# A change to a kernel

A Trainium2 kernel in raw Bass for eight cores. Each change is traced through the code before it is run; then its result is given, and at the end why.

## The inputs

From the reference program:

~~~python
kernel_name = 'mk_seq_preln_d1_jaxref_2048_45414f'
def setup_inputs(seed: int = 0):
    np.random.seed(seed)
    _w = jnp.asarray
    def _L0_attn_setup():
        import jax, jax.numpy as jnp
        import numpy as np
        ROPE_THETA = 10000.0
        def rope(t, rot_dim):
            S = t.shape[-2]
            half = rot_dim // 2
            inv_freq = 1.0 / ROPE_THETA ** (jnp.arange(0, rot_dim, 2, dtype=jnp.float32) / rot_dim)
            freqs = jnp.arange(S, dtype=jnp.float32)[:, None] * inv_freq[None, :]
            freqs = jnp.repeat(freqs, 2, axis=-1)
            cos, sin = (jnp.cos(freqs), jnp.sin(freqs))
            t_rot, t_pass = (t[..., :rot_dim], t[..., rot_dim:])
            x = t_rot.reshape(*t_rot.shape[:-1], half, 2)
            rh = jnp.stack([-x[..., 1], x[..., 0]], axis=-1).reshape(t_rot.shape)
            t_rot = t_rot * cos + rh * sin
            return jnp.concatenate([t_rot, t_pass], axis=-1)
        def feature_map(x):
            norm = jnp.sqrt(jnp.sum(x * x, axis=-1, keepdims=True))
            return x / jnp.maximum(norm, 1e-12)
        key = jax.random.key(seed)
        kx, kwi, kwo = jax.random.split(key, 3)
        B, S, D = (8, 4096, 2048)
        scale = 0.02
        return {'X': jax.random.normal(kx, (B, S, D), dtype=jnp.float32), 'W_in': jax.random.normal(kwi, (3 * D, D), dtype=jnp.float32) * scale, 'b_in': jnp.zeros((3 * D,), dtype=jnp.float32), 'W_out': jax.random.normal(kwo, (D, D), dtype=jnp.float32) * scale, 'b_out': jnp.zeros((D,), dtype=jnp.float32)}
    _L0_attn_in = _L0_attn_setup()
    def _L0_ffn_setup():
        import jax, jax.numpy as jnp
        import numpy as np
        B, S, D, E, TOPK = (4, 2048, 2048, 8, 2)
        key = jax.random.key(seed)
        k1, k2, k3 = jax.random.split(key, 3)
        x = jax.random.normal(k1, (B, S, D), dtype=jnp.float32)
        gate_w = jax.random.normal(k2, (E, D), dtype=jnp.float32) * 0.02
        expert_w = jax.random.normal(k3, (E, D, D), dtype=jnp.float32) / np.sqrt(D)
        expert_b = jnp.zeros((E, D), dtype=jnp.float32)
        return {'x': x, 'gate_w': gate_w, 'expert_w': expert_w, 'expert_b': expert_b}
    _L0_ffn_in = _L0_ffn_setup()
    _d = {
        "L0_attn_X": _L0_attn_in["X"],
        "L0_attn_W_in": _L0_attn_in["W_in"],
        "L0_attn_b_in": _L0_attn_in["b_in"],
        "L0_attn_W_out": _L0_attn_in["W_out"],
        "L0_attn_b_out": _L0_attn_in["b_out"],
        "L0_ffn_gate_w": _L0_ffn_in["gate_w"],
        "L0_ffn_expert_w": _L0_ffn_in["expert_w"],
        "L0_ffn_expert_b": _L0_ffn_in["expert_b"],
    }
    _x0 = _d["L0_attn_X"]
    _d["L0_attn_X"] = jax.random.normal(jax.random.fold_in(jax.random.key(seed), 1), (4, 2048, 2048), dtype=_x0.dtype)
    del _x0
    return _d
~~~

## The kernel

This version passes the check below. Parts that the changes do not touch are left out, as marked.

~~~python
import numpy as np
import ml_dtypes
import concourse.bass as bass
import concourse.mybir as mybir
from concourse.bass_utils import run_bass_kernel_spmd
F32 = mybir.dt.float32
BF16 = mybir.dt.bfloat16
U32 = mybir.dt.uint32
I32 = mybir.dt.int32
U8 = mybir.dt.uint8
AF = mybir.ActivationFunctionType
ALU = mybir.AluOpType
AXX = mybir.AxisListType.X
N_CORES = 8
LN_EPS = 1.0e-5
NORM_EPS = 1.0e-12
D = 2048
T = 2048
TO = 1024
ND = 16
NE = 8
NTA = T // 128
NTO = TO // 128
CH = 512
NR = 10
NB = 5
LAG = 6
NPB = 8
NS = 23
WC = [416, 416, 416, 416, 384]
CO = [0, 416, 832, 1248, 1664]
NC = len(WC)
RS = 16 * 416 * 2
EARLY = [2, 5, 8, 11, 14, 17]
LATE = [7, 15, 17, 18, 19, 20, 21, 22]
CAST_FROM = [4, 6, 3, 3, 3]
CAST = [(c, e) for c in range(NC) for e in range(CAST_FROM[c], NE)]
PIECES = [(c, e, h) for c, e in CAST for h in range(2)]
NSTG = 4
NG = 4
KORD = [0, 4, 1, 5, 2, 6, 3, 7, 8, 9, 10, 11, 12, 13, 14, 15]
G_K, G_V, G_Q, G_O, G_E = 0, 64, 128, 160, 192
def buf(e):
    return (e + 4) % 8
def k_group(o_pos, c):
    return c * 8 + o_pos if o_pos < 8 else 32 + (o_pos - 8) * 4 + c
class Program:
    def __init__(self):
        self.nc = bass.Bass("TRN2", target_bir_lowering=False, dynamic_dma_scratch_size=4096)
    def sb(self, name, shape, dtype, offset):
        return self.nc.alloc_sbuf_tensor_at(name, shape, dtype, offset=offset)
    def declare(self):
        nc = self.nc
        def inp(name, shape, dt=F32):
            return nc.dram_tensor(name, shape, dt, kind="ExternalInput").ap()
        self.x_all = inp("x_all", [T, D])
        self.cosT = inp("cosT", [4, 128, 4, CH], BF16)
        self.sinT = inp("sinT", [4, 128, 4, CH], BF16)
        self.w_k = inp("w_k", [ND, 128, D])
        self.w_v = inp("w_v", [ND, 128, D])
# ... lines 61 to 65 left out
        self.e_w = [inp(f"e_w{c}", [NE, 128, ND * WC[c]]) for c in range(NC)]
        self.e_b = inp("e_b", [NE, D])
        self.y = nc.dram_tensor("y", [TO, D], F32, kind="ExternalOutput").ap()
        K = 1024
        B = (nc.sbuf_base + 63) // 64 * 64
# ... lines 71 to 77 left out
        self.wr = [sb(f"wr{i}", [128, ND, 128], BF16, B + (128 + 4 * i) * K) for i in range(NR)]
# ... lines 79 to 92 left out
        def slot(j):
            return B + (4 * j if j < 18 else 180 + 4 * (j - 18)) * K
# ... lines 95 to 97 left out
        E = B + 200 * K
        self.oh = sb("oh", [128, 2 * NTO, 128], BF16, E)
        self.stg = [sb(f"stg{i}", [128, 416], F32, E + 1664 * i) for i in range(NSTG)]
        Z = E + 1664 * NSTG
        GAP = B + 72 * K
# ... lines 103 to 106 left out
        EB = Z + 3 * 3328
# ... lines 108 to 110 left out
        def pack(o, end, items):
            for name, shape, dt in items:
                n = int(np.prod(shape[1:])) * (2 if dt == BF16 else 4)
                self.small[name] = sb(name, shape, dt, o)
                o += (n + 31) // 32 * 32
            assert o <= end, o - end
# ... lines 117 to 149 left out
        self.x1a = nc.dram_tensor("x1a", [NC - 1, TO, 416], F32).ap()
        self.x1b = nc.dram_tensor("x1b", [TO, 384], F32).ap()
        self.x2d = nc.dram_tensor("x2d", [TO, D], BF16).ap()
        self.yd = [nc.dram_tensor(f"yd{c}", [2 * TO, WC[c]], F32).ap() for c in range(NC)]
        self.e_wb = [nc.dram_tensor(f"e_wb{c}", [n, 128, ND * WC[c]], BF16).ap() for c, n in enumerate(NE - a for a in CAST_FROM)]
        self.ps = [nc.alloc_psum_tensor(f"ps{i}", [128, 512], F32) for i in range(NB)]
        self.ptr = [nc.alloc_psum_tensor(f"ptr{i}", [128, 512], F32) for i in range(2)]
        self.psm = nc.alloc_psum_tensor("psm", [128, 512], F32)
        def sem(n):
            return nc.alloc_semaphore(n)
        self.d_x = [sem(f"d_x{i}") for i in range(3)]
        self.d_tab = [sem(f"d_tab{i}") for i in range(2)]
        self.d_w = [sem(f"d_w{i}") for i in range(NR)]
# ... lines 163 to 168 left out
        self.d_xg = [sem(f"d_xg{i}") for i in range(NS)]
# ... lines 170 to 180 left out
        self.d_out = sem("d_out")
        for n in ("iota", "ident", "stat", "std", "nm", "xln", "tr", "tre", "mm", "kev", "rope",
                  "sq", "add", "ss", "nrm", "vp", "avec", "qev", "qr", "xi", "xev",
                  "stat2", "std2", "nm2", "xln2", "xln2b", "tr2", "tre2", "tre2b", "lg", "lgc", "msk", "pp", "rw", "oh", "hot", "ix",
                  "idx", "tab", "wid", "tr3", "trea", "treb", "dst", "yev",
                  "dif", "wgt", "hotg", "gx", "gs", "eh", "opr", "cmb", "fout", "foutp"):
            self.small["s_" + n] = sem("s_" + n)
    def S(self, n):
        return self.small["s_" + n]
    def x_slot(self, t):
        return t if t < 5 else (t - 5) % 3
    def x_read(self, t):
        if t < 3:
            return self.d_x[t], 16
        if t < 5:
            return self.d_xi[t - 3], 16
        return self.d_x[(t - 5) % 3], 16 * ((t - 5) // 3 + 2)
    def wbuf(self, i, c):
        return self.ring[:, RS * i:RS * i + ND * WC[c] * 2].bitcast(BF16)
    def ps_tr(self, i):
        return self.ptr[i][:, :].bitcast(BF16)
    def landed(self, c, e):
        return 16 * (5 + (1 if e < 4 else 0) + c * (2 if e < len(EARLY) else 1))
    def stage(self, n):
        return self.stg0[n % 8] if n < NS else self.stg[(n - NS) % NSTG]
    def stored(self, n):
        return self.d_y0[n % 8] if n < NS else self.d_y[(n - NS) % NSTG]
    def bank(self, n):
        if n < NS:
            return self.ps[(G_E + n) % NB]
        return [*self.ptr, self.psm, *self.ps][(n - NS) % 8]
    def bank_free(self, te, G):
        p = G - NB
        if p < 0:
            return
        if p < G_V:
            te.wait_ge(self.S("kev"), p + 1)
        elif p < G_Q:
            te.wait_ge(self.S("vp"), p - G_V + 1)
        elif p < G_O:
            te.wait_ge(self.S("qev"), p - G_Q + 1)
        elif p < G_E:
            te.wait_ge(self.S("xev"), p - G_O + 1)
        else:
            te.wait_ge(self.S("yev"), p - G_E + 1)
    def pe(self, te):
        S = self.S
        sm = self.small
        def transpose_tile(t):
            te.wait_ge(S("xln"), t + 1)
            for b in range(2):
                n = 2 * t + b
                if n >= 2:
                    te.wait_ge(S("tre"), n - 1)
                for i in range(8):
                    dc = b * 8 + i
                    tr = te.transpose(self.ps_tr(b)[:, i * 128:(i + 1) * 128],
                                      self.xln[t % 2][:, dc * 128:(dc + 1) * 128],
                                      sm["ident"][:, :])
                tr.then_inc(S("tr"), 1)
        def proj(G, seq, c):
            ps = self.ps[G % NB]
            te.wait_ge(self.d_w[seq % NR], 16 * (seq // NR + 1))
            self.bank_free(te, G)
            xh = self.xlnT[c // 2]
            lo = (c % 2) * CH
            for dc in range(ND):
                mm = te.matmul(ps[:, :], self.wr[seq % NR][:, dc, :], xh[:, dc, lo:lo + CH],
                               start=(dc == 0), stop=(dc == ND - 1))
            mm.then_inc(S("mm"), 1)
        te.wait_ge(S("ident"), 1)
        for t in range(4):
            transpose_tile(t)
        for c in range(4):
            te.wait_ge(S("tre"), 8 * (c + 1))
            for j in range(8):
                proj(k_group(j, c), j, c)
                if j % 2 == 1 and c < 3:
                    transpose_tile(4 * (c + 1) + j // 2)
        for j in range(8, 16):
            for c in range(4):
                proj(k_group(j, c), j, c)
        for o in range(16):
            for c in range(4):
                proj(G_V + o * 4 + c, 16 + o, c)
                if o == 0 and c in (1, 3):
                    for cc in (c - 1, c):
                        if cc == 0:
# ... lines 269 to 277 left out
        def o_group(i):
            t, q = i // 4, i % 4
            G = G_O + i
            ps = self.ps[G % NB]
            if i == 0:
                te.wait_ge(S("qr"), 8)
                te.wait_ge(S("qev"), 32)
            if t == 0:
                te.wait_ge(self.d_wo[q], 16)
            self.bank_free(te, G)
            for dc in range(ND):
                mm = te.matmul(ps[:, :], self.yT[:, dc, t * 128:(t + 1) * 128],
                               self.wo[q][:, dc, :], start=(dc == 0), stop=(dc == ND - 1))
            mm.then_inc(S("mm"), 1)
        def transpose2(t):
            te.wait_ge(S("xln2"), t + 1)
            for b in range(2):
                if t == NTO - 1 and b == 1:
                    te.wait_ge(S("xln2b"), 1)
                n = 2 * t + b
                if n >= 2:
                    te.wait_ge(S("tre2"), n - 1)
                for i in range(8):
                    dc = b * 8 + i
                    tr = te.transpose(self.ps_tr(b)[:, i * 128:(i + 1) * 128],
                                      self.xln2[t % 2][:, dc * 128:(dc + 1) * 128],
                                      sm["ident"][:, :])
                tr.then_inc(S("tr2"), 1)
        def logits(t):
            if t == 0:
                te.wait_ge(self.d_cst, 16)
            else:
                te.wait_ge(S("lgc"), t)
                te.wait_ge(S("rw"), t)
            te.wait_ge(S("tre2"), 2 * t + (1 if t == NTO - 1 else 2))
            if t == NTO - 1:
                te.wait_ge(S("tre2b"), 1)
            for dc in range(ND):
                mm = te.matmul(self.psm[:, 0:NE], self.x2T[:, dc, :],
                               sm["gw"][:, dc, :], start=(dc == 0), stop=(dc == ND - 1))
            mm.then_inc(S("lg"), 1)
        def prefix(t):
            te.wait_ge(S("msk"), t + 1)
            if t > 0:
                te.wait_ge(S("rw"), t)
            mm = te.matmul(self.psm[:, 16:16 + NE], sm["upper"][:, :], sm["mb"][:, t, :],
                           start=True, stop=(t == 0))
            if t > 0:
                mm = te.matmul(self.psm[:, 16:16 + NE], sm["oneb"][:, :], sm["sb"][:, t, :],
                               start=False, stop=True)
            if t == NTO - 1:
                mm = te.matmul(self.psm[:, 32:32 + NE], sm["oneb"][:, :], sm["sb"][:, NTO, :],
                               start=True, stop=True)
            mm.then_inc(S("pp"), 1)
        for i in range(32):
            o_group(i)
            t = i // 4
            if t >= 2 and i % 4 == 1:
                prefix(t - 2)
            if t >= 1 and i % 4 == 2:
                transpose2(t - 1)
            if t >= 1 and i % 4 == 3:
                logits(t - 1)
        prefix(6)
        transpose2(7)
        logits(7)
        prefix(7)
        te.wait_ge(S("oh"), NTO)
        te.wait_ge(S("hot"), 1)
        for i in range(2 * NTO):
            mm = te.matmul(self.psm[:, 64:64 + 3 * NS], self.oh[:, i, :],
                           sm["hot"][:, i, :, :].rearrange("p a b -> p (a b)"),
                           start=(i == 0), stop=(i == 2 * NTO - 1))
        mm.then_inc(S("ix"), 1)
        RV = bass.RuntimeValue
        at = [te.alloc_register(f"at{j}") for j in range(NS)]
# ... lines 354 to 356 left out
        def transpose3(j):
            te.wait_ge(self.d_xg[j], 16)
            for b in range(2):
                if j > 0:
                    te.wait_ge(S("trea" if b == 0 else "treb"), j)
                for i in range(8):
                    dc = b * 8 + i
                    tr = te.transpose(self.ps_tr(b)[:, i * 128:(i + 1) * 128],
                                      self.xg[j][:, dc * 128:(dc + 1) * 128],
                                      sm["ident"][:, :])
                tr.then_inc(S("tr3"), 1)
        def expert(c, j):
            W = WC[c]
            n = c * NS + j
            ps = self.bank(n)
            if j < 7 or j == 8:
# ... lines 373 to 375 left out
                else:
                    te.wait_ge(self.d_w[buf(e)], self.landed(c, e))
            if c == 0:
                te.wait_ge(S("trea"), j + 1)
# ... lines 380 to 402 left out
            te.matmul(ps[:, 0:W], sm["eh"][0:NE, j:j + 1].to_broadcast([NE, 128]), self.eb[c % 2][:, 0:W],
                      start=False, stop=True).then_inc(S("mm"), 1)
        def gates():
            te.wait_ge(S("hotg"), 1)
            for i in range(2 * NTO):
                mm = te.matmul(self.psm[:, 160:160 + 3 * NS], self.oh[:, i, :],
                               sm["hotg"][:, i, :, :].rearrange("p a b -> p (a b)"),
                               start=(i == 0), stop=(i == 2 * NTO - 1))
            mm.then_inc(S("gx"), 1)
        transpose3(0)
        transpose3(1)
# ... lines 414 to 420 left out
    def act(self, s):
        S = self.S
        sm = self.small
        def apply(t):
            s.wait_ge(S("nm"), t + 1)
            if t >= 2:
                s.wait_ge(S("tr"), 2 * (t - 1))
            s.activation(out=self.xln[t % 2][:, :], in_=self.xs[self.x_slot(t)][:, :], func=AF.Identity,
                         scale=sm["rstd"][:, t:t + 1], bias=sm["negm"][:, t:t + 1]).then_inc(S("xln"), 1)
        def root(t):
            s.wait_ge(S("stat"), t + 1)
            s.activation(out=sm["std"][:, t:t + 1], in_=sm["stat"][:, t, 1:2], func=AF.Sqrt,
                         bias=sm["eps"][:, 0:1]).then_inc(S("std"), 1)
        def untranspose(t):
            h, tt = t // NTO, t % NTO
            for b in range(2):
                s.wait_ge(S("tr"), 2 * t + b + 1)
                s.activation(out=self.xlnT[h][:, 8 * b:8 * b + 8, tt * 128:(tt + 1) * 128],
                             in_=self.ps_tr(b)[:, :].rearrange("p (a b) -> p a b", a=8),
                             func=AF.Copy).then_inc(S("tre"), 1)
        def k_out(o_pos, c):
            G = k_group(o_pos, c)
            o = KORD[o_pos]
            s.wait_ge(S("mm"), G + 1)
            s.activation(out=self.kT[:, o, c * CH:(c + 1) * CH], in_=self.ps[G % NB][:, :],
                         func=AF.Identity, bias=sm["bcol"][:, o:o + 1]).then_inc(S("kev"), 1)
# ... lines 447 to 465 left out
        def square(n):
            if n == 0:
                s.wait_ge(S("rope"), 16)
            if n >= 8:
                s.drain()
            if n >= 2:
                s.wait_ge(S("add"), n - 1)
            s.activation(out=self.sq[n % 2][:, :], in_=self.kT[:, KORD[n], :],
                         func=AF.Square).then_inc(S("sq"), 1)
# ... lines 475 to 487 left out
        for qi in range(16):
            o = KORD[qi]
            for c in range(2):
                G = G_Q + qi * 2 + c
                s.wait_ge(S("mm"), G + 1)
                if qi == 0:
                    s.wait_ge(S("avec"), 1)
# ... lines 495 to 504 left out
        def residual(t):
            if t == 0:
                s.wait_ge(S("opr"), 1)
            s.wait_ge(self.d_xi[t % 4], 16 * (t // 4 + 1 + (t % 4 < 2)))
            s.activation(out=self.x1[t % 4][:, :], in_=self.x1[t % 4][:, :], func=AF.Identity,
                         scale=sm["opr"][:, t:t + 1], bias=sm["negm"][:, t:t + 1]).then_inc(S("xi"), 1)
        def untranspose2(t):
            for b in range(1 if t == NTO - 1 else 2):
                s.wait_ge(S("tr2"), 2 * t + b + 1)
                if b == 0 and t >= 1:
                    s.wait_ge(S("lg"), t)
                s.activation(out=self.x2T[:, 8 * b:8 * b + 8, :],
                             in_=self.ps_tr(b)[:, :].rearrange("p (a b) -> p a b", a=8),
                             func=AF.Copy).then_inc(S("tre2"), 1)
# ... lines 519 to 534 left out
        def untranspose3(j):
            s.wait_ge(S("tr3"), 2 * j + 1)
            s.activation(out=self.xg[j][:, 0:1024], in_=self.ps_tr(0)[:, :],
                         func=AF.Copy).then_inc(S("trea"), 1)
        def y_out(c, j):
            n = c * NS + j
            s.wait_ge(S("mm"), G_E + n + 1)
            if 8 <= n < NS:
                s.wait_ge(self.stored(n), 16 * (n // 8))
# ... lines 544 to 549 left out
            s.activation(out=self.stage(n)[:, 0:WC[c]], in_=self.bank(n)[:, 0:WC[c]],
                         func=AF.Identity, scale=sm["gs"][:, j:j + 1]).then_inc(S("yev"), 1)
        s.wait_ge(S("mm"), G_E)
        def load0(e):
            s.wait_ge(self.d_pc[e], 32)
            s.dma_start(out=self.wbuf(buf(e), 0), in_=self.e_wb[0][NE - 1 - e]).then_inc(self.d_first[e], 16)
        load0(4)
        load0(5)
# ... lines 558 to 576 left out
    def dve(self, v):
        S = self.S
        sm = self.small
# ... lines 580 to 600 left out
        def stats(t):
            xs = self.xs[self.x_slot(t)]
            v.wait_ge(*self.x_read(t))
            v.drain()
            for c in range(4):
                v.bn_stats(out=sm["bn6"][:, 6 * c:6 * c + 6], in_=xs[:, c * 512:(c + 1) * 512])
            v.drain()
            v.bn_aggr(out=sm["stat"][:, t, :], in_=sm["bn6"][:, :]).then_inc(S("stat"), 1)
        def scales(t):
            v.wait_ge(S("std"), t + 1)
            v.reciprocal(out=sm["rstd"][:, t:t + 1], in_=sm["std"][:, t:t + 1])
            v.drain()
            v.scalar_tensor_tensor(out=sm["negm"][:, t:t + 1], in0=sm["stat"][:, t, 0:1], scalar=-1.0,
                                   in1=sm["rstd"][:, t:t + 1], op0=ALU.mult,
                                   op1=ALU.mult).then_inc(S("nm"), 1)
        def rotate(ev, od, out_ev, out_od, tc, ts):
            v.drain()
            v.tensor_mul(out=self.rt[0][:, :], in0=ev, in1=tc)
            v.tensor_mul(out=self.rt[1][:, :], in0=od, in1=ts)
            v.tensor_mul(out=self.rt[2][:, :], in0=od, in1=tc)
            v.tensor_mul(out=self.rt[3][:, :], in0=ev, in1=ts)
            v.drain()
            v.tensor_sub(out=out_ev, in0=self.rt[0][:, :], in1=self.rt[1][:, :])
            return v.tensor_add(out=out_od, in0=self.rt[2][:, :], in1=self.rt[3][:, :])
        def rope_k(c, i):
            v.wait_ge(S("kev"), c * 8 + 2 * i + 2)
            v.wait_ge(self.d_tab[c % 2], 32 * (c // 2 + 1))
            ev = self.kT[:, i, c * CH:(c + 1) * CH]
            od = self.kT[:, 4 + i, c * CH:(c + 1) * CH]
            rotate(ev, od, ev, od, self.tcos[c % 2][:, i, :], self.tsin[c % 2][:, i, :]).then_inc(S("rope"), 1)
# ... lines 631 to 652 left out
        def v_out(n):
            o, c = n // 4, n % 4
            G = G_V + n
            v.wait_ge(S("mm"), G + 1)
            v.scalar_tensor_tensor(out=self.pb[n % NPB][:, :], in0=self.ps[G % NB][:, :],
                                   scalar=sm["bcol"][:, 16 + o:17 + o],
                                   in1=self.kT[:, o, c * CH:(c + 1) * CH],
                                   op0=ALU.add, op1=ALU.mult).then_inc(S("vp"), 1)
        def v_sum(n):
            o, c = n // 4, n % 4
            if n < 4:
                v.wait_ge(S("nrm"), c + 1)
                v.tensor_scalar(out=self.acc[:, c * CH:(c + 1) * CH], in0=self.acc[:, c * CH:(c + 1) * CH],
                                scalar1=NORM_EPS, scalar2=None, op0=ALU.max)
                v.drain()
                v.reciprocal(out=self.acc[:, c * CH:(c + 1) * CH], in_=self.acc[:, c * CH:(c + 1) * CH])
            v.drain()
            v.scalar_tensor_tensor(out=self.junk[:, :], in0=self.pb[n % NPB][:, :], scalar=1.0,
                                   in1=self.acc[:, c * CH:(c + 1) * CH], op0=ALU.mult, op1=ALU.mult,
                                   accum_out=sm["apart"][:, o, c:c + 1])
# ... lines 673 to 695 left out
        def add_bias(t):
            if t == 0:
                v.wait_ge(self.d_bo, 16)
            v.wait_ge(S("xi"), t + 1)
            v.tensor_add(out=self.x1[t % 4][:, :], in0=self.x1[t % 4][:, :], in1=self.bo[:, :])
        def o_out(i):
            t, q = i // 4, i % 4
            G = G_O + i
            v.wait_ge(S("mm"), G + 1)
            v.scalar_tensor_tensor(out=self.x1[t % 4][:, q * 512:(q + 1) * 512], in0=self.ps[G % NB][:, :],
                                   scalar=1.0, in1=self.x1[t % 4][:, q * 512:(q + 1) * 512],
                                   op0=ALU.mult, op1=ALU.add).then_inc(S("xev"), 1)
        def stats2(t, c):
            v.drain()
            v.bn_stats(out=sm["bn6"][:, 6 * c:6 * c + 6], in_=self.x1[t % 4][:, c * 512:(c + 1) * 512])
        def moments2(t):
            v.drain()
            v.bn_aggr(out=sm["st2"][:, t, :], in_=sm["bn6"][:, :]).then_inc(S("stat2"), 1)
        def scales2(t):
            v.wait_ge(S("std2"), t + 1)
            v.reciprocal(out=sm["rstd2"][:, t:t + 1], in_=sm["std2"][:, t:t + 1])
            v.drain()
            v.scalar_tensor_tensor(out=sm["negm2"][:, t:t + 1], in0=sm["st2"][:, t, 0:1], scalar=-1.0,
                                   in1=sm["rstd2"][:, t:t + 1], op0=ALU.mult,
                                   op1=ALU.mult).then_inc(S("nm2"), 1)
        def choose(t):
            v.wait_ge(S("lg"), t + 1)
            v.tensor_copy(out=sm["logit"][:, t, :], in_=self.psm[:, 0:NE]).then_inc(S("lgc"), 1)
            v.drain()
            v.max(out=sm["top"][:, t, :], in_=sm["logit"][:, t, :])
            v.drain()
            v.max_index(out=sm["topi"][:, t, :], in_max=sm["top"][:, t, :], in_values=sm["logit"][:, t, :])
            v.drain()
            v.tensor_copy(out=sm["topf"][:, t, :], in_=sm["topi"][:, t, 0:2])
            v.drain()
            v.tensor_scalar(out=sm["m"][:, 2 * t, :], in0=sm["iota_e"][:, :], scalar1=sm["topf"][:, t, 0:1],
                            scalar2=None, op0=ALU.is_equal)
            v.tensor_scalar(out=sm["m"][:, 2 * t + 1, :], in0=sm["iota_e"][:, :], scalar1=sm["topf"][:, t, 1:2],
                            scalar2=None, op0=ALU.is_equal)
            v.drain()
            v.tensor_add(out=sm["mb"][:, t, :], in0=sm["m"][:, 2 * t, :], in1=sm["m"][:, 2 * t + 1, :])
            v.drain()
            v.tensor_add(out=sm["sb"][:, t + 1, :], in0=sm["sb"][:, t, :],
                         in1=sm["mb"][:, t, :]).then_inc(S("msk"), 1)
        def place(t):
            v.wait_ge(S("pp"), t + 1)
            v.scalar_tensor_tensor(out=sm["junk8"][:, 0, :], in0=self.psm[:, 16:16 + NE], scalar=1.0,
                                   in1=sm["m"][:, 2 * t, :], op0=ALU.mult, op1=ALU.mult,
                                   accum_out=sm["rank"][:, 2 * t:2 * t + 1])
            v.scalar_tensor_tensor(out=sm["junk8"][:, 1, :], in0=self.psm[:, 16:16 + NE], scalar=1.0,
                                   in1=sm["m"][:, 2 * t + 1, :], op0=ALU.mult, op1=ALU.mult,
                                   accum_out=sm["rank"][:, 2 * t + 1:2 * t + 2]).then_inc(S("rw"), 1)
            v.drain()
            v.tensor_tensor(out=sm["ge"][:, :, :],
                            in0=sm["rank"][:, 2 * t:2 * t + 2].unsqueeze(2).to_broadcast([128, 2, 7]),
                            in1=sm["thr"][:, 1:NE].unsqueeze(1).to_broadcast([128, 2, 7]), op=ALU.is_ge)
            v.drain()
            v.tensor_reduce(out=sm["hi"][:, 2 * t:2 * t + 2], in_=sm["ge"][:, :, :], axis=AXX, op=ALU.add)
            v.drain()
            v.scalar_tensor_tensor(out=sm["lo"][:, 2 * t:2 * t + 2], in0=sm["hi"][:, 2 * t:2 * t + 2], scalar=-128.0,
                                   in1=sm["rank"][:, 2 * t:2 * t + 2], op0=ALU.mult, op1=ALU.add)
            v.drain()
            for k in range(2):
                o = v.tensor_scalar(out=self.oh[:, 2 * t + k, :], in0=sm["iota_f"][:, :],
                                    scalar1=sm["lo"][:, 2 * t + k:2 * t + k + 1], scalar2=None,
                                    op0=ALU.is_equal)
            o.then_inc(S("oh"), 1)
        add_bias(0)
        for t in range(NTO):
            v.drain()
            for q in range(4):
                o_out(4 * t + q)
                if q > 0:
                    stats2(t, q - 1)
                if q == 2 and t >= 2:
                    place(t - 2)
            stats2(t, 3)
            moments2(t)
            if t + 1 < NTO:
                add_bias(t + 1)
            scales2(t)
            if t == NTO - 1:
                v.drain()
                v.wait_ge(self.d_sx[t % 2], 16 * (t // 2))
                v.tensor_scalar(out=self.xln2[t % 2][:, 1024:D], in0=self.x1[t % 4][:, 1024:D],
                                scalar1=sm["rstd2"][:, t:t + 1], scalar2=sm["negm2"][:, t:t + 1],
                                op0=ALU.mult, op1=ALU.add).then_inc(S("xln2b"), 1)
            if t >= 1:
                choose(t - 1)
        place(6)
        v.wait_ge(S("tr2"), 2 * NTO)
        v.wait_ge(S("lg"), NTO - 1)
        v.tensor_copy(out=self.x2T[:, 8:16, :], in_=self.ps_tr(1)[:, :].rearrange("p (a b) -> p a b", a=8)
                      ).then_inc(S("tre2b"), 1)
        choose(7)
        EX = [128, NS, NE]
        HT = [128, 2 * NTO, NS]
        t = NTO - 1
# ... lines 794 to 811 left out
        v.tensor_tensor(out=sm["te"][:, :, :], in0=sm["low"][:, :, :],
                        in1=sm["til"][:, :].unsqueeze(1).to_broadcast([128, 2 * NE, NE]), op=ALU.mult)
        v.scalar_tensor_tensor(out=sm["lo"][:, 2 * t:2 * t + 2], in0=sm["hi"][:, 2 * t:2 * t + 2], scalar=-128.0,
                               in1=sm["rank"][:, 2 * t:2 * t + 2], op0=ALU.mult, op1=ALU.add)
# ... lines 816 to 839 left out
        v.drain()
        v.tensor_reduce(out=sm["ej"][:, :], in_=sm["cmp"][:, :, :], axis=AXX, op=ALU.add)
        v.wait_ge(S("ix"), 1)
        v.tensor_copy(out=sm["map"][:, :, :].rearrange("p a b -> p (a b)"), in_=self.psm[:, 64:64 + 3 * NS])
        v.drain()
        v.scalar_tensor_tensor(out=sm["dst0"][:, :], in0=sm["map"][:, 2, :], scalar=128.0, in1=sm["map"][:, 1, :],
                               op0=ALU.mult, op1=ALU.add)
        v.drain()
        v.tensor_scalar(out=sm["wrap"][:, :], in0=sm["dst0"][:, :], scalar1=1024.0, scalar2=-1024.0,
                        op0=ALU.is_ge, op1=ALU.mult)
        v.drain()
        v.tensor_add(out=sm["idx"][:, :], in0=sm["dst0"][:, :], in1=sm["wrap"][:, :]).then_inc(S("idx"), 1)
        v.tensor_scalar(out=sm["cj"][:, :], in0=sm["ej"][:, :], scalar1=float(NE - 1), scalar2=None, op0=ALU.min)
        v.tensor_scalar(out=sm["inv"][:, :], in0=sm["map"][:, 0, :], scalar1=-16384.0, scalar2=16384.0,
                        op0=ALU.mult, op1=ALU.add)
        v.drain()
        v.tensor_scalar(out=sm["st"][:, :], in0=sm["cj"][:, :], scalar1=4.0, scalar2=-8.0 * RS,
                        op0=ALU.is_ge, op1=ALU.mult)
        v.tensor_scalar(out=sm["cj"][:, :], in0=sm["cj"][:, :], scalar1=float(RS), scalar2=float(self.RB + 4 * RS),
                        op0=ALU.mult, op1=ALU.add)
        v.drain()
        v.tensor_add(out=sm["tab"][:, 0:NS], in0=sm["cj"][:, :], in1=sm["st"][:, :]).then_inc(S("tab"), 1)
        v.tensor_add(out=sm["dst"][:, :], in0=sm["dst0"][:, :], in1=sm["inv"][:, :]).then_inc(S("dst"), 1)
        v.tensor_tensor(out=sm["skip"][:, 0, :], in0=sm["se"][:, NE:2 * NE], in1=sm["early"][:, :], op=ALU.is_gt)
        v.tensor_tensor(out=sm["skip"][:, 1, :], in0=sm["se"][:, NE:2 * NE], in1=sm["early"][:, :], op=ALU.is_le)
        v.drain()
        for k in range(2):
            o = v.scalar_tensor_tensor(out=sm["wid"][:, k, :], in0=sm["skip"][:, k, :], scalar=4096.0,
                                       in1=sm["wrow"][:, :], op0=ALU.mult, op1=ALU.add)
        o.then_inc(S("wid"), 1)
        v.tensor_sub(out=sm["dif"][:, :, 0:1], in0=sm["top"][:, :, 0:1], in1=sm["top"][:, :, 1:2])
        v.tensor_sub(out=sm["dif"][:, :, 1:2], in0=sm["top"][:, :, 1:2],
# ... lines 872 to 890 left out
        def untranspose3(j):
            v.wait_ge(S("tr3"), 2 * j + 2)
            v.tensor_copy(out=self.xg[j][:, 1024:2048], in_=self.ps_tr(1)[:, :]).then_inc(S("treb"), 1)
# ... lines 894 to 903 left out
        def combine(m):
            W = WC[m // NG]
            xc = self.xc[m % 2][:, :, :].rearrange("p a b -> p (a b)")[:, 0:2 * W]
            y0 = self.y0[:, :, :].rearrange("p a b -> p (a b)")[:, 0:2 * W]
            y1 = self.y1[:, :, :].rearrange("p a b -> p (a b)")[:, 0:2 * W]
            v.wait_ge(self.d_xc[m % 2], 16 * (m // 2 + 1))
            v.wait_ge(self.d_yl, 32 * (m + 1))
            v.tensor_add(out=xc, in0=xc, in1=y0)
            v.drain()
            v.tensor_add(out=xc, in0=xc, in1=y1).then_inc(S("cmb"), 1)
# ... lines 914 to 922 left out
    def pool(self, g):
        S = self.S
        sm = self.small
# ... lines 926 to 931 left out
        g.iota(sm["thr"][:, :], [[128, NE]], channel_multiplier=0, allow_small_or_imprecise_dtypes=True)
        g.iota(sm["iota_p"][:, :], [[1, 1]], channel_multiplier=1,
               allow_small_or_imprecise_dtypes=True).then_inc(S("iota"), 1)
        def done_with(seq):
            if seq < 16:
                return k_group(seq, 3) + 1
            if seq < 32:
                return G_V + (seq - 16) * 4 + 4
            return G_Q + (seq - 32) * 2 + 2
        left = list(PIECES)
        def piece():
            c, e, h = left.pop(0)
            n = ND * WC[c] // 2
            g.dma_start(out=self.e_wb[c][NE - 1 - e, :, h * n:(h + 1) * n],
                        in_=self.e_w[c][NE - 1 - e, :, h * n:(h + 1) * n]).then_inc(self.d_pc[e], 16)
        for seq in range(48):
            if seq < 3:
                g.wait_ge(*self.x_read(seq + 1))
            if seq >= NR:
                g.wait_ge(S("mm"), done_with(seq - NR))
            if seq < 16:
                src = self.w_k[KORD[seq]]
            elif seq < 32:
                src = self.w_v[seq - 16]
            else:
                src = self.w_q[KORD[seq - 32]]
            g.dma_start(out=self.wr[seq % NR][:, :, :].rearrange("p a b -> p (a b)"),
                        in_=src).then_inc(self.d_w[seq % NR], 16)
            if seq == NR - 1:
                g.dma_start(out=sm["gw"][:, :, :].rearrange("p a b -> p (a b)"),
                            in_=self.g_w).then_inc(self.d_cst, 16)
                for t in (11, 15):
                    g.wait_ge(*self.x_read(t))
                    for _ in range(4):
                        piece()
            if 18 <= seq < 42:
                piece()
            if seq in (18, 22, 26, 28, 30, 32):
                piece()
            if seq in (29, 33, 37, 41):
                n = (seq - 29) // 4
                g.wait_ge(S("vp"), 16 * (n + 1))
                g.dma_start(out=self.wo[n][:, :, :].rearrange("p a b -> p (a b)"),
                            in_=self.w_o[n]).then_inc(self.d_wo[n], 16)
        lim_y = g.to_reg(2 * TO - 1)
        lim_w = g.to_reg(NE * 128 - 1)
        def load0(e):
            g.dma_start(out=self.wbuf(buf(e), 0), in_=self.e_w[0][NE - 1 - e]).then_inc(self.d_w[buf(e)], 16)
        def load(c, e, late):
            if (c, e) in CAST:
                src = self.e_wb[c]
                g.wait_ge(self.d_pc[e], 32 * sum((i, e) in CAST for i in range(c + 1)))
            else:
                src = self.e_w[c]
            if late and e < len(EARLY):
                g.wait_ge(self.d_w[buf(e)], self.landed(c, e) - 16)
            g.indirect_dma_start(out=self.wbuf(buf(e), c), out_offset=None, in_=src.rearrange("e p f -> (e p) f"),
                                 in_offset=bass.IndirectOffsetOnAxis(ap=sm["wid"][:, late, e:e + 1], axis=0),
                                 bounds_check=lim_w, oob_is_err=False).then_inc(self.d_w[buf(e)], 16)
        g.wait_ge(S("mm"), G_O)
        g.wait_ge(S("qr"), 8)
        for i in range(4):
            g.wait_ge(self.d_xi[i], 16 * (1 + (i < 2)))
        for e in range(4):
            load0(e)
        while left:
            piece()
        for i in range(4):
            g.wait_ge(self.d_x1[i], 64)
        for i in range(2):
            g.wait_ge(self.d_sx[i], 64)
        def load_bias(c):
            g.dma_start(out=self.eb[c % 2][:, 0:WC[c]],
                        in_=self.e_b[:, CO[c]:CO[c] + WC[c]]).then_inc(self.d_eb[c % 2], 16)
        g.wait_ge(S("hot"), 1)
        load_bias(0)
        load_bias(1)
        g.wait_ge(S("idx"), 1)
        def gather(j):
            g.indirect_dma_start(out=self.xg[j][:, :], out_offset=None, in_=self.x2d,
                                 in_offset=bass.IndirectOffsetOnAxis(ap=sm["idx"][:, j:j + 1], axis=0)
                                 ).then_inc(self.d_xg[j], 16)
        for j in range(8):
            gather(j)
        g.wait_ge(S("dst"), 1)
        g.wait_ge(S("wid"), 1)
        for c in range(NC):
            for j in range(NS):
                n = c * NS + j
                g.wait_ge(S("yev"), n + 1)
                g.indirect_dma_start(out=self.yd[c], out_offset=bass.IndirectOffsetOnAxis(ap=sm["dst"][:, j:j + 1], axis=0),
                                     in_=self.stage(n)[:, 0:WC[c]], in_offset=None,
                                     bounds_check=lim_y, oob_is_err=False).then_inc(self.stored(n), 16)
                if c == 0 and j + 8 < NS:
                    gather(j + 8)
                if c < NC - 1:
                    if j in EARLY:
                        load(c + 1, EARLY.index(j), 0)
                    if j in LATE:
                        load(c + 1, LATE.index(j), 1)
                if j == 0 and 1 <= c < NC - 1:
                    load_bias(c + 1)
        fin = self.fin[2]
# ... lines 1035 to 1040 left out
    def sp(self, s):
        S = self.S
        sm = self.small
        def table(c):
            k = c % 2
            s.dma_start(out=self.tcos[k][:, :, :], in_=self.cosT[c]).then_inc(self.d_tab[k], 16)
            s.dma_start(out=self.tsin[k][:, :, :], in_=self.sinT[c]).then_inc(self.d_tab[k], 16)
        for t in range(NTA):
# ... lines 1049 to 1054 left out
            s.dma_start(out=self.xs[self.x_slot(t)][:, :],
                        in_=self.x_all[t * 128:(t + 1) * 128, :]).then_inc(self.x_read(t)[0], 16)
            if t == 1:
                s.dma_start(out=sm["bcol"][:, :], in_=self.b_col).then_inc(self.d_bc, 16)
# ... lines 1059 to 1069 left out
        for k in range(2):
            s.dma_start(out=self.tcos[k][:, :, :], in_=self.cosT[k]).then_inc(self.d_tab[k], 16)
            s.dma_start(out=self.tsin[k][:, :, :], in_=self.sinT[k]).then_inc(self.d_tab[k], 16)
        s.wait_ge(S("mm"), G_O)
        s.wait_ge(S("qr"), 8)
        def x_in(t):
            s.dma_start(out=self.x1[t % 4][:, :],
                        in_=self.x_all[t * 128:(t + 1) * 128, :]).then_inc(self.d_xi[t % 4], 16)
# ... lines 1078 to 1095 left out
        def pairs(a, g):
            return a[g * 256:(g + 1) * 256, :].rearrange("(p i) w -> p (i w)", i=2)
        def flat(b, c):
            return b[:, :, :].rearrange("p i w -> p (i w)")[:, 0:2 * WC[c]]
        def out_rows(c, g):
            return self.y[g * 256:(g + 1) * 256, CO[c]:CO[c] + WC[c]].rearrange("(p i) w -> p i w", i=2)
        def all_rows(c):
            if c == 0:
                for k in range(8):
                    s.wait_ge(self.d_y0[k], 16 * ((NS - k + 7) // 8))
            else:
                for k in range(NSTG):
                    s.wait_ge(self.d_y[k], 16 * ((c * NS - k + NSTG - 1) // NSTG))
        def xc_in(m):
            c, g = m // NG, m % NG
            s.dma_start(out=flat(self.xc[m % 2], c), in_=pairs(self.x1a[c], g)).then_inc(self.d_xc[m % 2], 16)
        def y_in(m):
            c, g = m // NG, m % NG
            if g == 0:
                all_rows(c)
            for k, y in enumerate((self.y0, self.y1)):
                s.dma_start(out=flat(y, c),
                            in_=pairs(self.yd[c][k * TO:(k + 1) * TO, :], g)).then_inc(self.d_yl, 16)
        def xc_out(m):
            c, g = m // NG, m % NG
            s.dma_start(out=out_rows(c, g), in_=self.xc[m % 2][:, :, :]).then_inc(self.d_cs[m % 2], 16)
        M = (NC - 1) * NG
# ... lines 1123 to 1138 left out
        c = NC - 1
        s.wait_ge(S("mm"), G_E + c * NS + 9)
        for g in range(NG):
            s.dma_start(out=flat(self.fin[g][0], c), in_=pairs(self.x1b, g)).then_inc(self.d_fx, 16)
        all_rows(c)
        for g in range(NG):
            s.dma_start(out=flat(self.fin[g][1], c),
                        in_=pairs(self.yd[c][0:TO, :], g)).then_inc(self.d_fy[g], 16)
        for g in range(NG):
            if g == 2:
# ... lines 1149 to 1155 left out
    def build(self):
        self.declare()
        with self.nc.Block() as blk:
            blk.tensor(self.pe)
            blk.scalar(self.act)
            blk.vector(self.dve)
            blk.gpsimd(self.pool)
            blk.sync(self.sp)
        return self.nc
# ... lines 1165 to 1167 left out
    def by_tile(w):
        return np.ascontiguousarray(
            w[perm].reshape(ND, 128, ND, 128).transpose(0, 3, 2, 1).reshape(ND, 128, D))
    def by_chunk(w):
        return np.ascontiguousarray(
            w.reshape(ND, 128, 4, 512).transpose(2, 1, 0, 3).reshape(4, 128, ND * 512))
    def by_width(w, c):
        return np.ascontiguousarray(
            w.reshape(ND, 128, D)[:, :, CO[c]:CO[c] + WC[c]].transpose(1, 0, 2).reshape(128, ND * WC[c]))
    b3 = b_in.reshape(3, D)[:, perm].reshape(3, ND, 128)
    b_col = np.ascontiguousarray(np.concatenate([b3[1], b3[2], b3[0]], axis=0).T)
    inv = 1.0 / (10000.0 ** (np.arange(0, rot, 2, dtype=np.float64) / rot))
    ang = inv[:, None] * np.arange(T, dtype=np.float64)[None, :]
    def table(f):
        a = f(ang).astype(ml_dtypes.bfloat16)
        return a.reshape(4, 128, 4, CH).transpose(2, 1, 0, 3)
# ... lines 1184 to 1190 left out
def kernel(L0_attn_X, L0_attn_W_in, L0_attn_b_in, L0_attn_W_out, L0_attn_b_out,
           L0_ffn_gate_w, L0_ffn_expert_w, L0_ffn_expert_b):
    X = np.asarray(L0_attn_X, dtype=np.float32)
# ... lines 1194 to 1213 left out
~~~

## The check

Each version is built for the chip and then run in the instruction-level simulator with its race detector on. The run must end, and the outputs must be finite and agree with the reference within bounds. A version can fail by a data race, a semaphore race, a deadlock, NaN or inf, wrong values, a read of memory that it has not written, or a refusal by the build. The simulator fills memory that was never written with NaN and refuses most reads of bytes that still belong to an earlier tile.

## Change 1, to the kernel above

~~~diff
--- before.py
+++ after.py
@@ -33,13 +33,21 @@
 RS = 16 * 416 * 2
 EARLY = [2, 5, 8, 11, 14, 17]
 LATE = [7, 15, 17, 18, 19, 20, 21, 22]
-CAST_FROM = [4, 6, 3, 3, 3]
+CAST_FROM = [4, 4, 4, 4, 3]
 CAST = [(c, e) for c in range(NC) for e in range(CAST_FROM[c], NE)]
 PIECES = [(c, e, h) for c, e in CAST for h in range(2)]
 NSTG = 4
 NG = 4
 KORD = [0, 4, 1, 5, 2, 6, 3, 7, 8, 9, 10, 11, 12, 13, 14, 15]
 G_K, G_V, G_Q, G_O, G_E = 0, 64, 128, 160, 192
+def w_buf(seq):
+    return seq % NR if seq < 40 else 7 + (seq - 40) % 3
+def w_count(seq):
+    return sum(w_buf(i) == w_buf(seq) for i in range(seq + 1))
+def w_total(i):
+    return sum(w_buf(seq) == i for seq in range(48))
+def w_last(i, seq):
+    return max(k for k in range(seq) if w_buf(k) == i)
 def buf(e):
     return (e + 4) % 8
 def k_group(o_pos, c):
@@ -200,7 +208,7 @@
     def ps_tr(self, i):
         return self.ptr[i][:, :].bitcast(BF16)
     def landed(self, c, e):
-        return 16 * (5 + (1 if e < 4 else 0) + c * (2 if e < len(EARLY) else 1))
+        return 16 * (w_total(buf(e)) + (1 if e < 4 else 0) + c * (2 if e < len(EARLY) else 1))
     def stage(self, n):
         return self.stg0[n % 8] if n < NS else self.stg[(n - NS) % NSTG]
     def stored(self, n):
@@ -240,12 +248,12 @@
                 tr.then_inc(S("tr"), 1)
         def proj(G, seq, c):
             ps = self.ps[G % NB]
-            te.wait_ge(self.d_w[seq % NR], 16 * (seq // NR + 1))
+            te.wait_ge(self.d_w[w_buf(seq)], 16 * w_count(seq))
             self.bank_free(te, G)
             xh = self.xlnT[c // 2]
             lo = (c % 2) * CH
             for dc in range(ND):
-                mm = te.matmul(ps[:, :], self.wr[seq % NR][:, dc, :], xh[:, dc, lo:lo + CH],
+                mm = te.matmul(ps[:, :], self.wr[w_buf(seq)][:, dc, :], xh[:, dc, lo:lo + CH],
                                start=(dc == 0), stop=(dc == ND - 1))
             mm.then_inc(S("mm"), 1)
         te.wait_ge(S("ident"), 1)
@@ -332,13 +340,12 @@
         for i in range(32):
             o_group(i)
             t = i // 4
-            if t >= 2 and i % 4 == 1:
-                prefix(t - 2)
+            if t >= 1 and i % 4 == 1:
+                transpose2(t - 1)
             if t >= 1 and i % 4 == 2:
-                transpose2(t - 1)
+                logits(t - 1)
             if t >= 1 and i % 4 == 3:
-                logits(t - 1)
-        prefix(6)
+                prefix(t - 1)
         transpose2(7)
         logits(7)
         prefix(7)
@@ -765,11 +772,11 @@
             v.drain()
             for q in range(4):
                 o_out(4 * t + q)
-                if q > 0:
-                    stats2(t, q - 1)
-                if q == 2 and t >= 2:
+                stats2(t, q)
+                if q == 0 and t >= 2:
                     place(t - 2)
-            stats2(t, 3)
+                if q == 2 and t >= 1:
+                    choose(t - 1)
             moments2(t)
             if t + 1 < NTO:
                 add_bias(t + 1)
@@ -780,8 +787,6 @@
                 v.tensor_scalar(out=self.xln2[t % 2][:, 1024:D], in0=self.x1[t % 4][:, 1024:D],
                                 scalar1=sm["rstd2"][:, t:t + 1], scalar2=sm["negm2"][:, t:t + 1],
                                 op0=ALU.mult, op1=ALU.add).then_inc(S("xln2b"), 1)
-            if t >= 1:
-                choose(t - 1)
         place(6)
         v.wait_ge(S("tr2"), 2 * NTO)
         v.wait_ge(S("lg"), NTO - 1)
@@ -848,7 +853,8 @@
         v.tensor_scalar(out=sm["wrap"][:, :], in0=sm["dst0"][:, :], scalar1=1024.0, scalar2=-1024.0,
                         op0=ALU.is_ge, op1=ALU.mult)
         v.drain()
-        v.tensor_add(out=sm["idx"][:, :], in0=sm["dst0"][:, :], in1=sm["wrap"][:, :]).then_inc(S("idx"), 1)
+        v.tensor_add(out=sm["idx"][:, 0:8], in0=sm["dst0"][:, 0:8], in1=sm["wrap"][:, 0:8]).then_inc(S("idx"), 1)
+        v.tensor_add(out=sm["idx"][:, 18:20], in0=sm["dst0"][:, 18:20], in1=sm["wrap"][:, 18:20])
         v.tensor_scalar(out=sm["cj"][:, :], in0=sm["ej"][:, :], scalar1=float(NE - 1), scalar2=None, op0=ALU.min)
         v.tensor_scalar(out=sm["inv"][:, :], in0=sm["map"][:, 0, :], scalar1=-16384.0, scalar2=16384.0,
                         op0=ALU.mult, op1=ALU.add)
@@ -859,6 +865,10 @@
                         op0=ALU.mult, op1=ALU.add)
         v.drain()
         v.tensor_add(out=sm["tab"][:, 0:NS], in0=sm["cj"][:, :], in1=sm["st"][:, :]).then_inc(S("tab"), 1)
+        v.tensor_add(out=sm["wrap"][:, :], in0=sm["wrap"][:, :], in1=sm["inv"][:, :])
+        v.drain()
+        for a, b in ((8, 18), (20, NS)):
+            v.tensor_add(out=sm["idx"][:, a:b], in0=sm["dst0"][:, a:b], in1=sm["wrap"][:, a:b])
         v.tensor_add(out=sm["dst"][:, :], in0=sm["dst0"][:, :], in1=sm["inv"][:, :]).then_inc(S("dst"), 1)
         v.tensor_tensor(out=sm["skip"][:, 0, :], in0=sm["se"][:, NE:2 * NE], in1=sm["early"][:, :], op=ALU.is_gt)
         v.tensor_tensor(out=sm["skip"][:, 1, :], in0=sm["se"][:, NE:2 * NE], in1=sm["early"][:, :], op=ALU.is_le)
@@ -938,6 +948,8 @@
             if seq < 32:
                 return G_V + (seq - 16) * 4 + 4
             return G_Q + (seq - 32) * 2 + 2
+        def load0(e):
+            g.dma_start(out=self.wbuf(buf(e), 0), in_=self.e_w[0][NE - 1 - e]).then_inc(self.d_w[buf(e)], 16)
         left = list(PIECES)
         def piece():
             c, e, h = left.pop(0)
@@ -947,26 +959,30 @@
         for seq in range(48):
             if seq < 3:
                 g.wait_ge(*self.x_read(seq + 1))
+            if seq == 40:
+                g.wait_ge(S("mm"), done_with(34))
+                load0(0)
+                g.wait_ge(S("mm"), done_with(36))
+                load0(1)
             if seq >= NR:
-                g.wait_ge(S("mm"), done_with(seq - NR))
+                g.wait_ge(S("mm"), done_with(w_last(w_buf(seq), seq)))
             if seq < 16:
                 src = self.w_k[KORD[seq]]
             elif seq < 32:
                 src = self.w_v[seq - 16]
             else:
                 src = self.w_q[KORD[seq - 32]]
-            g.dma_start(out=self.wr[seq % NR][:, :, :].rearrange("p a b -> p (a b)"),
-                        in_=src).then_inc(self.d_w[seq % NR], 16)
+            g.dma_start(out=self.wr[w_buf(seq)][:, :, :].rearrange("p a b -> p (a b)"),
+                        in_=src).then_inc(self.d_w[w_buf(seq)], 16)
             if seq == NR - 1:
                 g.dma_start(out=sm["gw"][:, :, :].rearrange("p a b -> p (a b)"),
                             in_=self.g_w).then_inc(self.d_cst, 16)
-                for t in (11, 15):
-                    g.wait_ge(*self.x_read(t))
-                    for _ in range(4):
-                        piece()
-            if 18 <= seq < 42:
+                g.wait_ge(*self.x_read(15))
+                for _ in range(8):
+                    piece()
+            if 18 <= seq < 44:
                 piece()
-            if seq in (18, 22, 26, 28, 30, 32):
+            if seq in (18, 20, 22, 24, 26, 28, 30, 32):
                 piece()
             if seq in (29, 33, 37, 41):
                 n = (seq - 29) // 4
@@ -975,8 +991,7 @@
                             in_=self.w_o[n]).then_inc(self.d_wo[n], 16)
         lim_y = g.to_reg(2 * TO - 1)
         lim_w = g.to_reg(NE * 128 - 1)
-        def load0(e):
-            g.dma_start(out=self.wbuf(buf(e), 0), in_=self.e_w[0][NE - 1 - e]).then_inc(self.d_w[buf(e)], 16)
+        lim_t = g.to_reg(TO - 1)
         def load(c, e, late):
             if (c, e) in CAST:
                 src = self.e_wb[c]
@@ -992,10 +1007,9 @@
         g.wait_ge(S("qr"), 8)
         for i in range(4):
             g.wait_ge(self.d_xi[i], 16 * (1 + (i < 2)))
-        for e in range(4):
+        for e in range(2, 4):
             load0(e)
-        while left:
-            piece()
+        assert not left
         for i in range(4):
             g.wait_ge(self.d_x1[i], 64)
         for i in range(2):
@@ -1009,8 +1023,8 @@
         g.wait_ge(S("idx"), 1)
         def gather(j):
             g.indirect_dma_start(out=self.xg[j][:, :], out_offset=None, in_=self.x2d,
-                                 in_offset=bass.IndirectOffsetOnAxis(ap=sm["idx"][:, j:j + 1], axis=0)
-                                 ).then_inc(self.d_xg[j], 16)
+                                 in_offset=bass.IndirectOffsetOnAxis(ap=sm["idx"][:, j:j + 1], axis=0),
+                                 bounds_check=lim_t, oob_is_err=False).then_inc(self.d_xg[j], 16)
         for j in range(8):
             gather(j)
         g.wait_ge(S("dst"), 1)
~~~

### Trace

1. The diff, in order.
 - Constants: `CAST_FROM` becomes [4,4,4,4,3]. `w_buf`, `w_count`, `w_total` and `w_last` are new.
 - `landed`: the 5 becomes `w_total(buf(e))` (semaphores `d_w`).
 - `proj`: `wr` and `d_w` are indexed by `w_buf`.
 - PE output loop: `transpose2(t-1)`, `logits(t-1)` and `prefix(t-1)` at i%4 = 1, 2, 3; the trailing `prefix(6)` goes (banks `ptr`, `psm`).
 - DVE loop: `stats2(t,q)` directly follows `o_out`, `place(t-2)` moves to q=0 and `choose(t-1)` to q=2.
 - DVE `idx`: written in parts; columns 8–17 and 20–22 gain `inv`.
 - Pool: `load0(0)` and `load0(1)` move to seq 40, the pieces are redistributed, and one `x_read(11)` wait goes.
 - Pool `gather`: bounds check `lim_t` = 1023.

2. Weight buffers. Seq 0–39 keep seq%10. Seq 40–47 go to 7,8,9,7,8,9,7,8. `w_total` is 4 for buffers 0–6, then 7, 7, 6: 28+20 = 48, as required. At seq 40 `w_last(7,40)` is 37, so the pool waits mm ≥ 128+5·2+2 = 140. Seq 43 waits for seq 40's last read and seq 47 for seq 44's. PE waits `d_w[7]` ≥ 16·5 for seq 40 and 16·7 for seq 46. Each reuse waits for a matmul that itself waited for the previous load, so only one DMA is in flight per semaphore.

3. `landed`. For e=0, buf 4: 4 loads, one `load0`, then two per c, giving 80 at c=0 and 112 at c=1; the late load waits 96, which is the early one. For e=3, buf 7: 7+1 → 128. For e=4, buf 0: ACT's `load0` uses `d_first`, so 64 + 32c. All agree with the printed increments. Part of `expert` is left out; its visible wait uses `landed`.

4. Does the early `load0(0)` overwrite live bytes? `wbuf(4)` begins 4·13312 = 52 KiB into the ring. `RB` is not printed. Slots end at 72 KiB, `GAP` starts at 72 KiB and slot 18 sits at 180 KiB; a 104 KiB ring fits before 180 only if it starts at 72–76 KiB. With 76, buffer 4 is 128–141 KiB (`wr0`–`wr3`) and buffer 5 is 141–154 KiB (`wr3`–`wr6`, which ends at 156). mm ≥ 134 (`done_with(34)`) frees `wr0`–`wr4`; mm ≥ 138 frees through `wr6`. Seq 40 onward uses only `wr7`–`wr9`, from 156 KiB. Any start up to 78 KiB keeps the upper end safe. The lower end rests on the unseen base, but during the Q projections the `wr` tiles own 128 KiB and up. Buffers 6 and 7 still wait for mm ≥ G_O, `qr` and `d_xi`.

5. Do the new pool waits stall? mm 134 and 138 need seq 32–36, all issued before seq 40. PE's Q groups need `qev`, which ACT produces without the pool. The waits finish.

6. Pieces. CAST holds 4+4+4+4+5 = 21 pairs, 42 pieces. Issued: 8 at seq 9, 26 for seq 18–43, 8 extras: 42, so `assert not left` holds. `e_wb` rows: for c≤3, e=4 gives row 3 of 4; for c=4, e=3 gives row 4 of 5. e=3 at c=1..3 now reads `e_w`, as e<3 already does, by a casting DMA from GpSimd, which the Trainium skill's DMA page allows on that queue. `d_pc[e]` waits recompute from CAST: e=3 at c=4 waits 32, its only two pieces. The dropped `x_read(11)` wait guarded no buffer touched by the pieces, which move DRAM to DRAM; the x15 wait remains.

7. PE/DVE interleave, t=1. PE: group 5, `transpose2(0)`; group 6, `logits(0)`; group 7, `prefix(0)`. DVE at (1,2) takes `choose(0)`, waiting lg ≥ 1, which follows group 6 only. `prefix(0)` waits msk ≥ 1, from `choose(0)`; it does not need `o_out(7)`. For t=4, `logits(3)` waits lgc ≥ 3 (`choose(2)` at (3,2)) and rw ≥ 3 (`place(2)` at (4,0), needing pp ≥ 3 from `prefix(2)` at i=15). `bank_free` at i=18 needs xev ≥ 14, already given. At t=7, `prefix(6)` at i=31 waits msk ≥ 7 from (7,2); `place(6)` follows the loop, and `logits(7)` waits rw ≥ 7.

8. Could ACT close a cycle? `choose(t-1)` now precedes `scales2(t)` on DVE. If ACT ran its LayerNorm apply for t before `untranspose2(t-1)`, then `logits(t-1)` would never come. That order is in lines 519–534, left out. `untranspose2(t-1)` becomes ready in mid-tile, before `stat2(t)`, so the natural order is safe. This stays a residual doubt and not a finding.

9. `psm` bank. The Trainium skill's PSUM page makes two engines in one bank and quadrant a collision error. `logits(t)` writes after lgc ≥ t and rw ≥ t; `prefix(t)` writes after msk ≥ t+1 (the logit copy is past) and rw ≥ t. DVE reads their results only after lg or pp. PE and DVE therefore alternate.

10. DVE neighbours. `stats2` opens with a drain after each `o_out`; `moments2` drains before reading `bn6`. `place(t-2)` reads `m` written a tile earlier, with many drains between. After the loop, `place(6)` reads `m` from (7,2), also drained. `choose` drains between its dependent steps.

11. `idx` parts. Columns 0–7 carry the `idx` increment, and `gather(0..7)` read only those. Columns 18–19 keep plain values. `wrap += inv` comes two drains after `inv` is written, and another drain precedes columns 8–17 and 20–22. The pool reads them only after dst ≥ 1 and wid ≥ 1; the `wid` increment stands behind a later drain. Who could read a column too early? `gather(8)` is the first, inside the c=0 loop, after both waits.

12. Skipped rows. A pad slot has map 0, so idx = 16384 > 1023 and its row in `xg` is not written. The transpose then reads stale bytes; are they finite? Slots 8–17 occupy 32–72 KiB and 20–22 occupy 188–200 KiB; what lay there is in left-out lines. Columns 0–7, 18 and 19 are spared the skip. The 12 KiB of slots 20–22 matches two `xln2` tiles and `x2T`, all bf16, and 32–72 KiB suits `yT` and `wo`, bf16 too. Finite stale rows touch only pad outputs, whose scatter has `dst` beyond 2047 and is dropped. Valid rows have `inv` = 0, so their index is unchanged.

13. Weighing. No printed line shows a fault. The riskiest new access is the early `load0(0)`/`load0(1)` into former `wr` bytes, closed by `g.wait_ge(S("mm"), done_with(34))` and `done_with(36)`. Next come stale bytes in skipped rows (E or G) and the unseen ACT order (D). The forecast is a pass.

Verdict before the run: it passes the check (chance of passing: 79 in 100).

### Result

The version passed the check. It also gave the right result on a Trainium2 chip.

## Why change 1 passed

A near version failed with a semaphore race:

~~~text
SemaphoreRace: Pool (I-11127) increments semaphore 109:d_w4 from 64 to 80 and is not ordered after PE (I-2916)'s wait for it >= 64, which can be met by Pool (I-11107) (incremented it to 64) and also by this update: on hardware the wait may pass after either.
~~~

From that version to this one:

~~~diff
--- before.py
+++ after.py
@@ -961,5 +961,5 @@
                 g.wait_ge(*self.x_read(seq + 1))
             if seq == 40:
-                g.wait_ge(S("mm"), done_with(33))
+                g.wait_ge(S("mm"), done_with(34))
                 load0(0)
                 g.wait_ge(S("mm"), done_with(36))
~~~

The place most easily broken is `load0(0)`, now issued at seq 40. `buf(0)` is 4, so it adds 16 to `d_w[4]`, the semaphore on which `proj` still waits for seq 34: `w_count(34)` is 4 (seq 4, 14, 24, 34), hence `>= 64`. `g.wait_ge(S("mm"), done_with(34))` asks for 128 + 2·2 + 2 = 134. The 134th `mm` count comes from seq 34's second group, which PE runs after passing that wait, so the step from 64 to 80 falls behind it.

The near version used `done_with(33)`, 132. That proves seq 33 finished and says nothing of seq 34. The message names exactly this pair: Pool's 64 to 80 on `d_w4` against PE's wait for `>= 64`.

The rule behind the message, for this pair: the increment must be ordered after the wait that it could also meet, or after the increments that the wait counted. The DMA page gives the harm: two DMAs in flight on one semaphore can fill each other's count before the first has landed. The near version on a chip: not run.

`load0(1)` is safe likewise: `d_w[5]` is awaited by seq 35, and `done_with(36)` is 138. In the earlier kernel both loads stood behind `g.wait_ge(S("mm"), G_O)`, 160.

The trace in hindsight. Step 4 reached the deciding line, but closed it as a question of bytes: "mm ≥ 134 (`done_with(34)`) frees `wr0`–`wr4`". On its own layout buffer 4 ends at 141 KiB inside `wr3`, which 132 would also free; the count on `d_w[4]` needs at least 133, and no step tests that for the early loads. Step 2 argues such ordering only for the `wr` reloads.

Step 6, "e=3 at c=1..3 now reads `e_w`": only c=2 and c=3 change; at c=1 the old `CAST_FROM` value 6 already sent e=3 to `e_w`.

Steps 4, 8 and 12 leaned on the unseen ring base, ACT order and slot contents. The pass settles the doubts of 8 and 12 for this program and input.

To carry over. When a load is hoisted onto a semaphore that earlier loads still use, check that its wait proves the consumer has passed its last wait on that semaphore, or that the loads which that wait counts have landed, besides proving that the destination bytes are free.
